# A change to a kernel

A Trainium2 kernel in raw Bass. Each change is traced through the code before it is run; then its result is given, and at the end why.

## The kernel

This version passes the check below. Parts that the changes do not touch are left out, as marked.

~~~python
import math
from contextlib import ExitStack
import numpy as np
import concourse.bass as bass
from concourse import mybir
F32 = mybir.dt.float32
F32R = mybir.dt.float32r
ALU = mybir.AluOpType
ACT = mybir.ActivationFunctionType
AX = mybir.AxisListType
P = 128
EPS = 1e-5
MASKED = 1e37
FLOOR = 1e36
TAKEN = -3e38
SENTINEL = 1e37
NCONST = 15
def apart(eng, passed):
    eng.sem_inc(passed, 1)
def need(eng, sem, value):
    if isinstance(value, int) and value <= 0:
        return
    eng.wait_ge(sem, value)
class Steps:
    def __init__(self, eng, sem, it, per, before=0, per_trip=None):
        self.eng, self.sem, self.per, self.n = eng, sem, per, 0
        self.ranked = {}
        self.base = it * (per if per_trip is None else per_trip) + before
    def inc(self, ins):
        ins.then_inc(self.sem, 1)
        self.n += 1
    def wait(self, n=None):
        self.eng.wait_ge(self.sem, self.base + (self.n if n is None else n))
    def close(self):
        assert self.n == self.per, (self.n, self.per)
def build(nc, a, out):
    B, N, C = a["x"].shape
    NT = N // P
    T = B * NT
    H = 16
    D1 = a["wv1"].shape[1] // H
    TOT = P * NT * (NT + 1) // 2
    OFF = [P * i * (i + 1) // 2 for i in range(NT)]
    SLOTS = H * NT
    E0, _, I0 = a["w1_0"].shape
    E1, _, I1 = a["w1_1"].shape
    with ExitStack() as ctx:
        def sb(name, shape, dt=F32):
            return ctx.enter_context(nc.sbuf_tensor(name, shape, dt))
        def sem(name):
            return ctx.enter_context(nc.semaphore(name))
# ... lines 52 to 68 left out
        rb0 = sb("rb0", [P, E0])
        rw1 = sb("rw1", [P, E1])
        b1t0 = sb("b1t0", [P, E0 * I0 // P])
        b1t1 = sb("b1t1", [P, E1 * I1 // P])
        b2s0 = sb("b2s0", [E0, C])
        b2s1 = sb("b2s1", [E1, C])
        banks = [ctx.enter_context(nc.psum_tensor(f"bank{i}", [P, 512], F32)) for i in range(8)]
        x_loaded = sem("x_loaded")
        const_loaded = sem("const_loaded")
        consts = sem("consts")
        passed = sem("passed")
        CONST_LOADS = [
            (scale_in, a["scale_rows"]), (bo0, a["b_out"].partition_broadcast(P)),
            (bo1, a["b_proj"].partition_broadcast(P)), (bv1, a["b_v"].partition_broadcast(P)),
            (bqk_in, a["b_qk"]), (rw0, a["router_w"]), (rb0, a["router_b"].partition_broadcast(P)),
            (rw1, a["w_router"]), (b1t0, a["b1_0"]), (b1t1, a["b1_1"]), (b2s0, a["b2_0"]),
            (b2s1, a["b2_1"]), (headrow, a["headrow"]),
        ]
        with nc.Block() as block:
            @block.sync
            def _(sp):
                xd = a["x"].rearrange("b (t p) c -> p (b t) c", p=P)
                for q in range(4):
                    sp.dma_start(x_tok[:, q * T // 4:(q + 1) * T // 4, :],
                                 xd[:, q * T // 4:(q + 1) * T // 4, :]).then_inc(x_loaded, 16)
            @block.scalar
            def _(act):
                for dst, src in CONST_LOADS:
                    act.dma_start(dst[:], src).then_inc(const_loaded, 16)
            @block.gpsimd
            def _(pool):
                c = Steps(pool, consts, 0, NCONST)
                for t, v in ((ident, 0.0), (strict, 1.0), (ones, 1.0), (notdiag, 1.0), (pen0, 0.0),
                             (rneg, -1.0), (causal, 0.0)):
                    c.inc(pool.memset(t[:], v))
                c.wait()
                last = slice(N - P, N)
                def select(t, cmp, fill, base, chan, step):
                    c.inc(pool.affine_select(out=t, in_=t, compare_op=cmp, fill=fill, base=base,
                                             pattern=[[step, P]], channel_multiplier=chan))
                select(ident[:], ALU.not_equal, 1.0, 0, 1, -1)
                select(strict[:], ALU.is_gt, 0.0, 0, -1, 1)
                select(notdiag[:], ALU.not_equal, 0.0, 0, 1, -1)
                select(pen0[:, last], ALU.is_gt, MASKED, 0, 1, -1)
                select(rneg[:, last], ALU.is_gt, 0.0, 0, 1, -1)
                select(causal[:, last], ALU.is_ge, -MASKED, 0, 1, -1)
                c.wait()
                pool.wait_ge(const_loaded, 16 * len(CONST_LOADS))
                c.inc(pool.tensor_scalar(scale0[:], scale_in[:], -1.0, None, ALU.mult))
                c.inc(pool.tensor_scalar(bqs[:], bqk_in[:, 0, :], -1.0 / math.sqrt(D1), None, ALU.mult))
                c.wait()
                c.close()
        def attention(layer):
            L1 = layer == 1
            with ExitStack() as at:
                def sbt(name, shape, dt=F32):
                    return at.enter_context(nc.sbuf_tensor(f"{name}{layer}", shape, dt))
                def s_(name):
                    return at.enter_context(nc.semaphore(f"{name}{layer}"))
                UNITS = H if L1 else 4
                PER = H // UNITS
                NCH = H * D1 // P if L1 else 1
                VW = D1 if L1 else 32
                AHEAD = 4
                NP = 8
                LOS = 2 if L1 else 4
                TURN = 8
                BIAS = 4
                EXP = 3
                LAG = 2
                PTB = 4
                OUTS = ((3, (0, 1)), (6, (2, 3))) if L1 else ((3, (0, 1, 2, 3)),)
                V_SLOTS = (18, 22, 26, 30, 42, 46, 50, 54) if L1 else (18, 42)
                XB_SLOT = 54 if L1 else 40
                NV = len(V_SLOTS)
                NO = len(OUTS)
                GROUP = 2 * NT if L1 else SLOTS
                OEV = SLOTS // GROUP
                SUMS = 2 * NT if L1 else PER * NT
                HG = GROUP // NT
                HR = P // HG
                R_T, R_Q, R_K, R_S, R_D, R_TOP, R_PEN, R_ADJ = 9, 10, 11, 12, 16, 20, 59, 60
                NB = 3 + 2 * NT if L1 else 1
                st = sbt("st", [P, T, 6])
                mv = sbt("mv", [P, T, 2])
                ve = sbt("ve", [P, T])
                sd = sbt("sd", [P, T])
                rs = sbt("rs", [P, T])
                xn = sbt("xn", [P, NT, C])
                wq = sbt("wq", [P, UNITS, P])
                wk = sbt("wk", [P, UNITS, P])
                wv = sbt("wv", [P, H * D1 if L1 else C])
                wo = sbt("wo", [P, NCH, C])
                xb_next = sbt("xb_next", [P, N])
                xb = sbt("xb", [P, N])
                q_full = sbt("q_full", [P, N])
                k_full = sbt("k_full", [P, N])
                q_hi = sbt("q_hi", [P, 2, N], F32R)
                q_lo = sbt("q_lo", [P, 2, N], F32R) if L1 else None
                k_st = sbt("k_st", [P, 2, N], F32R)
                q_head = None if L1 else sbt("q_head", [P, 2, N], F32R)
                v_st = sbt("v_st", [P, NT, H * VW])
                probs = sbt("probs", [P, NP, N])
                rowmin = sbt("rowmin", [P, NP])
                rsum = sbt("rsum", [P, 2 * SUMS])
                rinv = sbt("rinv", [P, NT, HG])
                rinv_wide = sbt("rinv_wide", [P, NT, P])
                rb = sbt("spread_inv", [P, N])
                pt = sbt("pt", [P, PTB, N])
                yt = sbt("yt", [P, NCH, N])
                if L1:
                    adj = sbt("adj", [P, TOT])
                    rq_full = sbt("rq_full", [P, N])
                    rk_full = sbt("rk_full", [P, N])
                    rq_hi = sbt("rq_hi", [P, N], F32R)
                    rq_lo = sbt("rq_lo", [P, N], F32R)
                    rk_st = sbt("rk_st", [P, N], F32R)
                    rl = sbt("relu", [P, NT, N])
                    w0 = sbt("w0", [P, NT, N + 8])
                    w1 = sbt("w1", [P, NT, N + 8])
                    top = sbt("top", [P, NT, 8])
                    KEEP = max(1, int(N * 0.2)) - 1
                    PAD = -KEEP % 8
                    ROUNDS = (KEEP + PAD) // 8
                s_bank = banks[0:2]
                t_bank = banks[2:4]
                turn_bank = banks[4]
                n_bank = banks[5]
                o_bank = banks[6:8] if L1 else [banks[6]]
                w_loaded = s_("w_loaded")
                preset = s_("preset")
                dve_step = s_("dve_step")
                var_ready = s_("var_ready")
                root_ready = s_("root_ready")
                xn_ready = s_("xn_ready")
                n_filled = s_("n_filled")
                n_read = s_("n_read")
                xb_ready = s_("xb_ready")
                v_proj = s_("v_proj")
                v_ready = s_("v_ready")
                q_proj = s_("q_proj")
                k_proj = s_("k_proj")
                q_copied = s_("q_copied")
                k_copied = s_("k_copied")
                q_rounded = s_("q_rounded")
                k_rounded = s_("k_rounded")
                lo_ready = s_("lo_ready")
                head_ready = s_("head_ready")
                scores = s_("scores")
# ... lines 218 to 235 left out
                def need(eng, sem, value):
                    if isinstance(value, int) and value <= 0:
                        return
                    eng.wait_ge(sem, value + (sem.name in from_one))
                def start(eng, sems):
                    for sem in sems:
                        eng.sem_inc(sem, 1)
                def unit_at(s):
                    h, i = divmod(s, NT)
                    if i or h % PER:
                        return None
                    return h // PER + (2 if L1 else 1)
                def outs_before(b, s):
                    return (b + s // SLOTS - 1) * NO + sum(o < s % SLOTS for o, _ in OUTS)
                def values_before(b, s):
                    n = (b + s // SLOTS) * NV + NV // 2 + sum(v < s % SLOTS for v in V_SLOTS)
                    return min(n, B * NV) if isinstance(n, int) else n
                def copied_by_dve(m):
                    return m % NT in () if L1 else m % NT == 3
                def pt_wait(eng, b, m):
                    h, i = divmod(m, NT)
                    per = sum(copied_by_dve(j) for j in range(NT))
                    by_dve = sum(copied_by_dve(j) for j in range(i + 1))
                    if copied_by_dve(m):
                        need(eng, pt_dve, (b * H + h) * per + by_dve)
                    else:
                        need(eng, pt_act, (b * H + h) * (NT - per) + i + 1 - by_dve)
                def turn_free(pe, b, s):
                    need(pe, x_ready, outs_before(b, s))
                    need(pe, v_ready, values_before(b, s))
                def pe_q(pe, b, u):
                    if not L1 or u % UNITS == 0:
                        need(pe, xb_ready, b + u // UNITS + 1)
                    need(pe, k_copied, b * UNITS + u)
                    pe.matmul(turn_bank[:], wq[:, u % UNITS, :], xb[:], start=True, stop=True).then_inc(q_proj, 1)
                def pe_k(pe, b, u):
                    need(pe, q_copied, b * UNITS + u + 1)
                    pe.matmul(turn_bank[:], wk[:, u % UNITS, :], xb[:], start=True, stop=True).then_inc(k_proj, 1)
                def pe_value(pe, n, j, units):
                    need(pe, k_copied, units)
# ... lines 276 to 291 left out
                def pe_out(pe, n, part):
                    _, tiles = OUTS[part]
                    need(pe, o_ready, (n + 1) * OEV)
                    need(pe, x_ready, n * NO + part)
                    if not (isinstance(n, int) and n == B - 1):
                        need(pe, k_copied, n * UNITS + unit_after(SLOTS + OUTS[part][0]))
                    for i in tiles:
                        for ch in range(NCH):
                            mm = pe.matmul(turn_bank[:, i * P:(i + 1) * P], yt[:, ch, i * P:(i + 1) * P],
                                           wo[:, ch, :], start=(ch == 0), stop=(ch == NCH - 1))
                    mm.then_inc(out_proj, 1)
                def pe_next_x(pe, n):
                    need(pe, xn_ready, n + 1)
                    need(pe, n_read, n * NB)
                    for i in range(NT):
                        mm = pe.transpose(n_bank[:, i * P:(i + 1) * P], xn[:, i, :], ident[:])
                    mm.then_inc(n_filled, 1)
                def pe_rank_unit(pe, n, k):
                    need(pe, n_read, n * NB + k)
                    w = wq if k == 1 else wk
                    pe.matmul(n_bank[:], w[:, 0, :], xb_next[:], start=True, stop=True).then_inc(n_filled, 1)
                def pe_rank_scores(pe, n, i):
                    need(pe, n_read, n * NB + 3 + i)
                    if i == 0:
                        need(pe, rank_lo, 2 * n + 2)
                    K, rows = P * (i + 1), slice(i * P, (i + 1) * P)
                    pe.matmul(n_bank[:, 0:K], rq_hi[:, rows], rk_st[:, 0:K], start=True, stop=False)
                    pe.matmul(n_bank[:, 0:K], rq_lo[:, rows], rk_st[:, 0:K], start=False, stop=True)\
                        .then_inc(n_filled, 1)
                def pe_decay(pe, n, i):
                    need(pe, n_read, n * NB + 3 + NT + i)
                    need(pe, relu_ready, n * NT + i + 1)
                    diag = slice(P * i, P * (i + 1))
                    mm = pe.matmul(n_bank[:, diag], strict[:], rl[:, i, diag], start=True, stop=True)
                    if i:
                        pe.matmul(n_bank[:, 0:P * i], strict[:], rl[:, i, 0:P * i], start=True, stop=False,
                                  skip_group_check=True)
                    for r in range(i):
                        mm = pe.matmul(n_bank[:, 0:P * (r + 1)], ones[:], rl[:, r, 0:P * (r + 1)],
                                       start=False, stop=(r == i - 1), skip_group_check=True)
                    mm.then_inc(n_filled, 1)
                def pe_score(pe, b, m):
                    h, i = divmod(m, NT)
                    u = h // PER
                    K = P * (i + 1)
                    dst = s_bank[m % 2][:, 0:K]
                    rows = slice(i * P, (i + 1) * P)
                    need(pe, biased, b * SLOTS + m - 1)
                    if i == 0:
                        need(pe, lo_ready, b * UNITS * LOS + LOS * (u + 1))
                    if L1:
                        pe.matmul(dst, q_hi[:, u % 2, rows], k_st[:, u % 2, 0:K], start=True, stop=False)
                        mm = pe.matmul(dst, q_lo[:, u % 2, rows], k_st[:, u % 2, 0:K], start=False, stop=True)
                    else:
                        if i == 0:
                            need(pe, head_ready, b * H + h + 1)
                        mm = pe.matmul(dst, q_head[:, h % 2, rows], k_st[:, u % 2, 0:K], start=True, stop=True)
                    mm.then_inc(scores, 1)
                def pe_transpose(pe, b, s):
                    need(pe, exped, b * SLOTS + s + 1)
                    pt_wait(pe, b, s - 2)
                    for kb in range(s % NT + 1):
                        mm = pe.transpose(t_bank[s % 2][:, kb * P:(kb + 1) * P],
                                          probs[:, s % NP, kb * P:(kb + 1) * P], ident[:])
                    mm.then_inc(transposed, 1)
                def pe_spread(pe, b, n):
                    need(pe, widened, b * OEV + n + 1)
                    need(pe, spread_copied, b * OEV + n)
                    need(pe, o_ready, b * OEV + n)
                    bank = o_bank[(n + 1) % 2] if L1 else banks[7]
                    for i in range(NT):
                        mm = pe.transpose(bank[:, i * P:(i + 1) * P], rinv_wide[:, i, :], ident[:])
                    mm.then_inc(spread, 1)
                def pe_pv(pe, b, s):
                    h, i = divmod(s % SLOTS, NT)
                    pt_wait(pe, b, s)
                    if s % SLOTS == 0:
                        need(pe, v_ready, (b + s // SLOTS) * NV + NV // 2)
                    if s % SLOTS == SLOTS // 2:
                        need(pe, v_ready, (b + 1) * NV)
                    if s % GROUP == 0:
                        need(pe, o_ready, b * OEV + s // GROUP - (1 if L1 else 0))
                        if L1:
                            need(pe, spread_copied, b * OEV + s // GROUP)
                    bank = o_bank[s // GROUP % 2] if L1 else o_bank[0]
                    row = (h % 2) * D1 if L1 else 32 * (h // 4)
                    for kb in range(i + 1):
                        first = kb == 0 and (L1 or (i == 0 and h % 4 == 0))
                        last = kb == i and (L1 or h % 4 == 3)
                        mm = pe.matmul(bank[row:row + VW, i * P:(i + 1) * P],
                                       v_st[:, kb, h * VW:(h + 1) * VW],
                                       pt[:, s % PTB, kb * P:(kb + 1) * P],
                                       start=first, stop=last, skip_group_check=True)
                    mm.then_inc(pv_done, 1)
                def pe_slots(pe, b, slots, last):
                    for s in slots:
                        if s < SLOTS and not last and s >= TURN:
                            if s == R_T:
                                pe_next_x(pe, b + 1)
                            if L1 and s == R_Q:
                                pe_rank_unit(pe, b + 1, 1)
                            if L1 and s == R_K:
                                pe_rank_unit(pe, b + 1, 2)
                            if L1 and R_S <= s < R_S + NT:
                                pe_rank_scores(pe, b + 1, s - R_S)
                            if L1 and R_D <= s < R_D + NT:
                                pe_decay(pe, b + 1, s - R_D)
                        for k, product in ((0, pe_q), (1, pe_k)):
                            u = unit_at(s - k)
                            if s >= k and u is not None and (u < UNITS or not last):
                                if k == 0:
                                    turn_free(pe, b, s)
                                product(pe, b, u)
                        if s in V_SLOTS:
                            j = V_SLOTS.index(s)
                            if j < NV // 2:
                                pe_value(pe, b, j + NV // 2, b * UNITS + min(unit_after(s), UNITS if last else 99))
                            elif not last:
                                pe_value(pe, b + 1, j - NV // 2, b * UNITS + unit_after(s))
                        for part, (o, _) in enumerate(OUTS):
                            if s == SLOTS + o:
                                pe_out(pe, b, part)
                        if s + AHEAD < SLOTS or not last:
                            pe_score(pe, b, s + AHEAD)
                        if 0 <= s and (s < SLOTS or not last):
                            pe_transpose(pe, b, s)
                        if s >= LAG and (s - LAG < SLOTS or not last):
                            pe_pv(pe, b, s - LAG)
                        if s >= 0 and s % GROUP == GROUP - 1 and (s < SLOTS or not last):
                            pe_spread(pe, b, s // GROUP)
                def unit_after(s):
                    h = s // NT
                    return h // PER + (2 if L1 else 1) + 1
                def pe_program(pe):
                    start(pe, (pv_done, spread, out_proj))
                    pe.wait_ge(w_loaded, 64)
                    pe_next_x(pe, 0)
                    if L1:
                        pe_rank_unit(pe, 0, 1)
                        pe_rank_unit(pe, 0, 2)
                        for i in range(NT):
                            pe_rank_scores(pe, 0, i)
                        for i in range(NT):
                            pe_decay(pe, 0, i)
                    for u in range(unit_at(0)):
                        pe_q(pe, 0, u)
                        pe_k(pe, 0, u)
                    for j in range(NV // 2):
                        pe_value(pe, 0, j, unit_at(0))
                    pe_slots(pe, 0, range(-AHEAD, TURN), False)
                    with pe.Fori(0, B - 1) as b:
                        pe_slots(pe, b, range(TURN, SLOTS + TURN), False)
                    pe_slots(pe, B - 1, range(TURN, SLOTS + TURN), True)
                def dve_stats(dve, c):
                    for t in range(T):
                        c.inc(dve.bn_stats(st[:, t, :], x_tok[:, t, :]))
                    c.wait()
                    for t in range(T):
                        c.inc(dve.bn_aggr(mv[:, t, :], st[:, t, :]))
                    c.wait()
                    dve.tensor_scalar(ve[:], mv[:, :, 1], EPS, None, ALU.add).then_inc(var_ready, 1)
                    dve.wait_ge(root_ready, 1)
                    c.inc(dve.reciprocal(rs[:], sd[:]))
                    c.wait()
                def dve_norm(dve, n):
                    need(dve, n_filled, (n - 1) * NB + 1)
                    for i in range(NT):
                        t = bass.ds(n * NT + i, 1)
                        ins = dve.tensor_scalar(xn[:, i, :], x_tok[:, t, :].rearrange("p a c -> p (a c)"),
                                                mv[:, t, 0:1].rearrange("p a c -> p (a c)"), rs[:, t],
                                                ALU.subtract, ALU.mult)
                    ins.then_inc(xn_ready, 1)
                def dve_relu(dve, c, n, i):
                    K = P * (i + 1)
                    need(dve, n_filled, n * NB + 4 + i)
                    dve.scalar_tensor_tensor(out=rl[:, i, 0:K], in0=n_bank[:, 0:K], scalar=0.0,
                                             in1=rneg[:, N - K:N], op0=ALU.min, op1=ALU.mult).then_inc(n_read, 1)
                    need(dve, n_read, n * NB + 4 + i)
                    dve.memset(rl[:, i, 0:1], 0.0).then_inc(relu_ready, 1)
                def dve_decay(dve, c, n, i):
                    K = P * (i + 1)
                    need(dve, n_filled, n * NB + 4 + NT + i)
                    dve.scalar_tensor_tensor(out=w0[:, i, 0:K], in0=n_bank[:, 0:K], scalar=-1.0,
                                             in1=causal[:, N - K:N], op0=ALU.mult, op1=ALU.add).then_inc(n_read, 1)
                RANKING = [(r, i, take) for r in range(ROUNDS) for take in (False, True)
                           for i in range(NT)] if L1 else []
                def dve_rank(dve, c, k):
                    r, i, take = RANKING[k]
                    src = w0 if r == 0 else w1
                    W = P * (i + 1) + PAD
                    if r or take:
                        c.wait(c.ranked[i])
                        apart(dve, passed)
                    if take:
                        c.inc(dve.match_replace(out=w1[:, i, 0:W], in_to_replace=top[:, i, :],
                                                in_values=src[:, i, 0:W], imm_value=TAKEN))
                    else:
                        c.inc(dve.max(top[:, i, :], src[:, i, 0:W]))
                    c.ranked[i] = c.n
                def dve_penalty(dve, c):
                    c.wait()
                    for i in range(NT):
                        K = P * (i + 1)
                        c.inc(dve.tensor_scalar(w1[:, i, 0:K], w1[:, i, 0:K], TAKEN / 2, MASKED, ALU.is_gt, ALU.mult))
                    c.wait()
                    for i in range(NT):
                        blk = w1[:, i, P * i:P * (i + 1)]
                        c.inc(dve.tensor_tensor(blk, blk, notdiag[:], ALU.mult))
                def dve_adj(dve, c, n):
                    need(dve, biased, n * SLOTS)
                    apart(dve, passed)
                    c.wait()
                    for i in range(NT):
                        K = P * (i + 1)
                        c.inc(dve.tensor_tensor(adj[:, OFF[i]:OFF[i] + K], w1[:, i, 0:K], w0[:, i, 0:K], ALU.subtract))
                    c.wait()
                RANK_STEPS = ROUNDS * 2 * NT + 3 * NT if L1 else 0
# ... lines 509 to 523 left out
                def dve_round(dve, b, u):
                    need(dve, q_copied, b * UNITS + u + 1)
                    need(dve, scores, b * SLOTS + (u - 1) * PER * NT)
                    dve.tensor_copy(q_hi[:, u % 2, :], q_full[:]).then_inc(q_rounded, 1)
                def dve_head(dve, b, h):
                    need(dve, lo_ready, (b * UNITS + h // PER + 1) * LOS)
                    need(dve, scores, b * SLOTS + (h - 1) * NT)
                    dve.tensor_scalar(q_head[:, h % 2, :], q_hi[:, h // PER % 2, :].bitcast(F32),
                                      headrow[:, h % PER:h % PER + 1], None, ALU.mult).then_inc(head_ready, 1)
                def dve_bias(dve, b, m):
                    K = P * (m % NT + 1)
                    k = m % NP
                    need(dve, scores, b * SLOTS + m + 1)
                    need(dve, transposed, b * SLOTS + m - NP + 1)
                    apart(dve, passed)
                    bias = adj[:, OFF[m % NT]:OFF[m % NT] + K] if L1 else pen0[:, N - K:N]
                    dve.tensor_tensor_reduce(probs[:, k, 0:K], s_bank[m % 2][:, 0:K], bias, 1.0, FLOOR,
                                             ALU.add, ALU.min, rowmin[:, k:k + 1]).then_inc(biased, 1)
                def dve_copy(dve, b, s):
                    K = P * (s % NT + 1)
                    need(dve, transposed, b * SLOTS + s + 1)
                    need(dve, pv_done, b * SLOTS + s + 1 - PTB)
                    dve.tensor_copy(pt[:, s % PTB, 0:K], t_bank[s % 2][:, 0:K]).then_inc(pt_dve, 1)
                def dve_invert(dve, c, b, g):
# ... lines 548 to 552 left out
                    else:
                        need(dve, spread, b * OEV)
                        c.inc(dve.tensor_scalar(src, src, 0.5, None, ALU.max))
                        c.wait()
                        dst = rinv[:, :, g * PER:(g + 1) * PER]
                    dve.reciprocal(dst, src.rearrange("p (h i) -> p i h", i=NT)).then_inc(inverted, 1)
                    if (g + 1) * SUMS % GROUP == 0:
                        need(dve, inverted, b * (SLOTS // SUMS) + g + 1)
                        dve.tensor_copy(rinv_wide[:].rearrange("p i (h r) -> p i h r", r=HR),
                                        rinv[:].unsqueeze(3).to_broadcast([P, NT, HG, HR])).then_inc(widened, 1)
                def dve_outputs(dve, b, n):
                    need(dve, pv_done, b * SLOTS + (n + 1) * GROUP)
                    need(dve, spread_copied, b * OEV + n + 1)
                    need(dve, out_proj, b * NO)
                    dve.tensor_tensor(yt[:, n, :], o_bank[n % len(o_bank)][:], rb[:], ALU.mult).then_inc(o_ready, 1)
                def dve_add(dve, c, n, part):
                    _, tiles = OUTS[part]
                    need(dve, out_proj, n * NO + part + 1)
                    k = len(tiles)
                    xs = x_tok[:, bass.ds(n * NT + tiles[0], k), :]
                    o = turn_bank[:, tiles[0] * P:(tiles[-1] + 1) * P].rearrange("p (t c) -> p t c", c=C)
                    c.inc(dve.tensor_tensor(xs, xs, o, ALU.add))
                    c.wait()
                    bo = bo1 if L1 else bo0
                    dve.tensor_tensor(xs, xs, bo[:].unsqueeze(1).to_broadcast([P, k, C]), ALU.add).then_inc(x_ready, 1)
                def dve_slots(dve, c, b, slots, last):
                    for s in slots:
                        for part, (o, _) in enumerate(OUTS):
                            if s == SLOTS + o + 1:
                                dve_add(dve, c, b, part)
                        if not last and L1 and s == R_ADJ:
                            dve_adj(dve, c, b + 1)
                        if s + BIAS >= 0 and (s + BIAS < SLOTS or not last):
                            dve_bias(dve, b, s + BIAS)
                        if s == TURN and not last:
                            dve_norm(dve, b + 1)
                        u = unit_at(s - 1)
                        if s >= 1 and u is not None and (u < UNITS or not last):
                            dve_round(dve, b, u)
                        if not L1 and s >= 0 and s % NT == 1 and (s // NT + 2 < H or not last):
                            dve_head(dve, b, s // NT + 2)
                        if s >= 0 and copied_by_dve(s) and (s < SLOTS or not last):
                            dve_copy(dve, b, s)
                        if s >= GROUP and s % GROUP == LAG:
                            dve_outputs(dve, b, s // GROUP - 1)
                        if s - 1 in V_SLOTS:
                            j = V_SLOTS.index(s - 1)
                            if j < NV // 2:
                                dve_value(dve, b, j + NV // 2)
                            elif not last:
                                dve_value(dve, b + 1, j - NV // 2)
                        if 0 <= s < SLOTS and s % SUMS == SUMS - 2:
                            dve_invert(dve, c, b, s // SUMS)
                        if s >= SLOTS and s % SUMS == SUMS - 2 and not last:
                            dve_invert(dve, c, b + 1, s % SLOTS // SUMS)
                        if not last and L1 and s >= TURN:
                            if R_S <= s < R_S + NT:
                                dve_relu(dve, c, b + 1, s - R_S)
                            if R_D <= s < R_D + NT:
                                dve_decay(dve, c, b + 1, s - R_D)
                            if s == R_TOP:
                                need(dve, n_read, (b + 2) * NB)
                                apart(dve, passed)
                            for k in range(len(RANKING)):
                                if s == R_TOP + k * (R_PEN - R_TOP) // len(RANKING):
                                    dve_rank(dve, c, k)
                            if s == R_PEN:
                                dve_penalty(dve, c)
                def dve_program(dve):
                    start(dve, (x_ready, o_ready, inverted))
                    if L1:
                        for i in range(NT):
                            K = P * (i + 1)
# ... lines 626 to 635 left out
                    if L1:
                        for i in range(NT):
                            dve_relu(dve, c, 0, i)
                        for i in range(NT):
                            dve_decay(dve, c, 0, i)
                    for u in range(unit_at(0)):
                        dve_round(dve, 0, u)
                    if not L1:
                        dve_head(dve, 0, 0)
                        dve_head(dve, 0, 1)
                    for j in range(NV // 2):
                        dve_value(dve, 0, j)
                    if L1:
# ... lines 649 to 653 left out
                        dve_adj(dve, c, 0)
                    dve_slots(dve, c, 0, range(-AHEAD, TURN), False)
                    c.close()
                    tail = NO + (0 if L1 else SLOTS // SUMS)
# ... lines 658 to 663 left out
                    c = Steps(dve, dve_step, B - 1, tail, head, per)
                    dve_slots(dve, c, B - 1, slots, True)
                    c.close()
                def act_next_x(act, n):
                    need(act, n_filled, n * NB + 1)
                    need(act, v_proj, n * NV - NV // 2)
                    need(act, xb_ready, n)
                    act.activation(xb_next[:], n_bank[:], ACT.Copy).then_inc(n_read, 1)
                def act_rank_q(act, n):
                    need(act, n_filled, n * NB + 2)
                    act.activation(rq_full[:], n_bank[:], ACT.Identity, bias=bqs[:, 0:1],
                                   scale=-1.0 / math.sqrt(D1)).then_inc(n_read, 1)
                    need(act, n_read, n * NB + 2)
                    act.activation(rq_hi[:], rq_full[:], ACT.Copy).then_inc(rank_q, 1)
                def act_rank_k(act, n):
                    need(act, n_filled, n * NB + 3)
                    act.activation(rk_full[:], n_bank[:], ACT.Identity, bias=bqk_in[:, 1, 0:1]).then_inc(n_read, 1)
                    need(act, n_read, n * NB + 3)
                    act.activation(rk_st[:], rk_full[:], ACT.Copy).then_inc(rank_k, 1)
                def act_q(act, b, u):
                    g = b * UNITS + u
                    need(act, q_proj, g + 1)
                    need(act, lo_ready, g * LOS)
                    if L1:
                        act.activation(q_full[:], turn_bank[:], ACT.Identity, bias=bqs[:, u % UNITS:u % UNITS + 1],
                                       scale=-1.0 / math.sqrt(D1)).then_inc(q_copied, 1)
                    else:
                        act.activation(q_full[:], turn_bank[:], ACT.Copy,
                                       scale=scale0[:, u % UNITS:u % UNITS + 1]).then_inc(q_copied, 1)
                def act_k(act, b, u):
                    g = b * UNITS + u
                    need(act, k_proj, g + 1)
                    if L1:
                        act.activation(k_full[:], turn_bank[:], ACT.Identity,
                                       bias=bqk_in[:, 1, u % UNITS:u % UNITS + 1]).then_inc(k_copied, 1)
                    else:
                        act.activation(k_full[:], turn_bank[:], ACT.Copy).then_inc(k_copied, 1)
                    need(act, k_copied, g + 1)
                    need(act, scores, b * SLOTS + (u - 1) * PER * NT)
                    act.activation(k_st[:, u % 2, :], k_full[:], ACT.Copy).then_inc(k_rounded, 1)
                def act_exp(act, b, m):
                    K = P * (m % NT + 1)
                    k, r = m % NP, m % (2 * SUMS)
                    need(act, biased, b * SLOTS + m + 1)
                    if m % SUMS == 0:
                        need(act, inverted, b * (SLOTS // SUMS) + m // SUMS - 1)
                    act.activation(probs[:, k, 0:K], probs[:, k, 0:K], ACT.Exp, bias=rowmin[:, k:k + 1],
                                   scale=-1.0, accum_out=rsum[:, r:r + 1]).then_inc(exped, 1)
                def act_copy(act, b, s):
                    K = P * (s % NT + 1)
                    need(act, transposed, b * SLOTS + s + 1)
                    need(act, pv_done, b * SLOTS + s + 1 - PTB)
                    act.activation(pt[:, s % PTB, 0:K], t_bank[s % 2][:, 0:K], ACT.Copy).then_inc(pt_act, 1)
                def act_spread(act, b, n):
                    need(act, spread, b * OEV + n + 1)
                    need(act, o_ready, b * OEV + n)
                    bank = o_bank[(n + 1) % 2] if L1 else banks[7]
                    act.activation(rb[:], bank[:], ACT.Copy).then_inc(spread_copied, 1)
                def act_slots(act, b, slots, last):
                    for s in slots:
                        if not last and s >= TURN:
                            if s == R_T:
                                act_next_x(act, b + 1)
                            if L1 and s == R_Q:
                                act_rank_q(act, b + 1)
                            if L1 and s == R_K:
                                act_rank_k(act, b + 1)
                        if s + EXP >= 0 and (s + EXP < SLOTS or not last):
                            act_exp(act, b, s + EXP)
                        if s >= 0 and not copied_by_dve(s) and (s < SLOTS or not last):
                            act_copy(act, b, s)
                        for k, step in ((0, act_q), (1, act_k)):
                            u = unit_at(s - k)
                            if s >= k and u is not None and (u < UNITS or not last):
                                step(act, b, u)
                        if s >= 0 and s % GROUP == GROUP - 1 and (s < SLOTS or not last):
                            act_spread(act, b, s // GROUP)
                def act_program(act):
                    start(act, (spread_copied,))
                    need(act, var_ready, 1)
                    act.activation(sd[:], ve[:], ACT.Sqrt).then_inc(root_ready, 1)
                    act_next_x(act, 0)
                    if L1:
                        act_rank_q(act, 0)
                        act_rank_k(act, 0)
                    for u in range(unit_at(0)):
                        act_q(act, 0, u)
                        act_k(act, 0, u)
                    act_slots(act, 0, range(-AHEAD, TURN), False)
                    with act.Fori(0, B - 1) as b:
                        act_slots(act, b, range(TURN, SLOTS + TURN), False)
                    act_slots(act, B - 1, range(TURN, SLOTS + TURN), True)
                def pool_xb(pool, n):
                    need(pool, n_read, n * NB + 1)
                    need(pool, k_proj, n * UNITS)
                    need(pool, v_proj, n * NV)
                    apart(pool, passed)
                    pool.tensor_copy(xb[:], xb_next[:]).then_inc(xb_ready, 1)
                    need(pool, xb_ready, n + 1)
                def pool_rank_lo(pool, n):
                    need(pool, rank_q, n + 1)
                    pool.tensor_tensor(rq_lo[:], rq_full[:], rq_hi[:].bitcast(F32), ALU.subtract).then_inc(rank_lo, 1)
                    need(pool, rank_lo, 2 * n + 1)
                    need(pool, rank_k, n + 1)
                    pool.tensor_tensor(rk_st[64:P, :], rk_full[64:P, :], rk_st[64:P, :].bitcast(F32),
                                       ALU.subtract).then_inc(rank_lo, 1)
                    need(pool, rank_lo, 2 * n + 2)
                def pool_unit(pool, b, u):
                    lo = (b * UNITS + u) * LOS
                    k = u % 2
                    need(pool, q_rounded, b * UNITS + u + 1)
                    if L1:
                        pool.tensor_tensor(q_lo[:, k, :], q_full[:], q_hi[:, k, :].bitcast(F32),
                                           ALU.subtract).then_inc(lo_ready, 1)
                    else:
                        pool.tensor_tensor(q_hi[64:P, k, :], q_full[64:P, :], q_hi[64:P, k, :].bitcast(F32),
                                           ALU.subtract).then_inc(lo_ready, 1)
                    need(pool, k_rounded, b * UNITS + u + 1)
                    for n, rows in enumerate([slice(64, P)] if L1 else [slice(32, 64), slice(96, P)]):
                        need(pool, lo_ready, lo + n + 1)
                        pool.tensor_tensor(k_st[rows, k, :], k_full[rows, :], k_st[rows, k, :].bitcast(F32),
                                           ALU.subtract).then_inc(lo_ready, 1 + n)
                    need(pool, lo_ready, lo + LOS)
                def pool_slots(pool, b, slots, last):
                    for s in slots:
                        if not last and s >= TURN:
                            if L1 and s == R_K:
                                pool_rank_lo(pool, b + 1)
                            if s == XB_SLOT:
                                pool_xb(pool, b + 1)
                        u = unit_at(s)
                        if s >= 0 and u is not None and (u < UNITS or not last):
                            pool_unit(pool, b, u)
                def pool_program(pool):
                    pool_xb(pool, 0)
                    if L1:
                        pool_rank_lo(pool, 0)
                    for u in range(unit_at(0)):
                        pool_unit(pool, 0, u)
                    pool_slots(pool, 0, range(0, TURN), False)
                    with pool.Fori(0, B - 1) as b:
                        pool_slots(pool, b, range(TURN, SLOTS + TURN), False)
                    pool_slots(pool, B - 1, range(TURN, SLOTS + TURN), True)
                with nc.Block() as block:
                    @block.sync
                    def _(sp):
                        for dst, name in ((wq, "wq"), (wk, "wk"), (wv, "wv"), (wo, "wo")):
                            sp.dma_start(dst[:], a[f"{name}{layer}"]).then_inc(w_loaded, 16)
                        sp.wait_ge(w_loaded, 64)
                    @block.tensor
                    def _(pe):
                        pe_program(pe)
                    @block.vector
                    def _(dve):
                        dve_program(dve)
                    @block.scalar
                    def _(act):
                        act_program(act)
                    @block.gpsimd
                    def _(pool):
                        pool_program(pool)
        def experts(layer):
            E, I, TOPK = (E0, I0, 4) if layer == 0 else (E1, I1, 1)
# ... lines 827 to 830 left out
            NF = I // P
            PADW = 8 - TOPK
            RW = E + PADW
            CH = T * P // 512
            TC = T // CH
            w1d, w2d = a[f"w1_{layer}"], a[f"w2_{layer}"]
            with ExitStack() as at:
                def sbt(name, shape, dt=F32):
                    return at.enter_context(nc.sbuf_tensor(f"m{layer}_{name}", shape, dt))
                def s_(name):
                    return at.enter_context(nc.semaphore(f"m{layer}_{name}"))
# ... lines 842 to 894 left out
                def act_rounds(f):
                    return f % 2 == 0
                ROUND_D = sum(not act_rounds(f) for f in range(NF))
# ... lines 898 to 911 left out
                def pe_second(pe, e, u, k):
                    n = e * CH + k
                    need(pe, lo_ready, (n + 1) * NF)
                    need(pe, acc, n - 1)
                    for i in range(TC):
                        dst = o_bank[k % 2][:, i * P:(i + 1) * P]
                        rows = slice(i * P, (i + 1) * P)
                        for f in range(NF):
                            pe.matmul(dst, hid_hi[:, k % 2, f, rows], w2_hi[:, u, f, :], start=(f == 0), stop=False)
                            pe.matmul(dst, hid_hi[:, k % 2, f, rows], w2_lo[:, u, f, :], start=False, stop=False)
                            mm = pe.matmul(dst, hid_lo[:, k % 2, f, rows], w2_hi[:, u, f, :], start=False, stop=(f == NF - 1))
                    mm.then_inc(expert_out, 1)
                def pe_pair(pe, t, last):
                    for u in range(2):
                        e = t * 2 + u
                        for k in range(CH):
                            if k < CH - 1:
                                pe_first(pe, e, u, k + 1)
                            elif u == 0:
                                pe_first(pe, e + 1, 1, 0)
                            elif not last:
                                pe_first(pe, e + 1, 0, 0)
                            pe_second(pe, e, u, k)
# ... lines 935 to 988 left out
                def dve_acc(dve, e, u, k):
                    n = e * CH + k
                    need(dve, expert_out, n + 1)
                    if not isinstance(n, int) or n >= CH:
                        need(dve, acc, n - CH + 1)
                    for i in range(TC):
                        tile = TC * k + i
                        ins = dve.scalar_tensor_tensor(
                            out=x_tok[:, tile, :], in0=o_bank[k % 2][:, i * P:(i + 1) * P],
                            scalar=comb[:, tile, bass.ds(e, 1)], in1=x_tok[:, tile, :],
                            op0=ALU.mult, op1=ALU.add)
                    ins.then_inc(acc, 1)
                def dve_pair(dve, t, last):
                    for u in range(2):
                        e = t * 2 + u
                        for k in range(CH):
                            if k < CH - 1:
                                dve_low(dve, e, u, k + 1)
                            elif u == 0:
                                dve_low(dve, e + 1, 1, 0)
                            elif not last:
                                dve_low(dve, e + 1, 0, 0)
                            dve_acc(dve, e, u, k)
                def dve_program(dve):
# ... lines 1013 to 1018 left out
                    c.wait()
                    c.inc(dve.tensor_scalar(ve[:], mv[:, :, 1], EPS, None, ALU.add))
                    c.wait()
                    dve.sem_inc(var_ready, 1)
# ... lines 1023 to 1068 left out
                    step.wait()
                    step.inc(dve.tensor_scalar(pk[:, :, 0:E], pk[:, :, 0:E], 0.0, None, ALU.is_lt))
                    step.wait()
                    step.inc(dve.tensor_tensor(comb[:], pr[:, :, 0:E], pk[:, :, 0:E], ALU.mult))
# ... lines 1073 to 1115 left out
                def act_pair(act, t):
                    for u in range(2):
                        for k in range(CH):
                            act_hidden(act, t * 2 + u, u, k)
                def act_program(act):
                    act.wait_ge(var_ready, 1)
                    act.activation(sd[:], ve[:], ACT.Sqrt).then_inc(root_ready, 1)
                    for q in range(CH):
                        act.wait_ge(xnt_ready, q + 1)
                        act.activation(xt[:, q * 512:(q + 1) * 512], banks[6 + q % 2][:], ACT.Copy).then_inc(xt_ready, 1)
                    act.wait_ge(shifted, 1)
                    act.activation(pr[:, :, 0:E], lg[:], ACT.Exp).then_inc(router_exp, 1)
                    act_pair(act, 0)
                    with act.Fori(1, E // 2) as t:
                        act_pair(act, t)
                def pool_split(pool, e, u, t):
                    need(pool, weights[u], 32 * (t + 1))
                    need(pool, expert_out, (e - 1) * CH)
                    n = e * 4
                    for step, (hi, lo, raw) in enumerate(((w1_hi[:, u, :], w1_lo[:, u, :], w1s[:, u, :]),
                                                          (w2_hi[:, u], w2_lo[:, u], w2s[:, u]))):
                        apart(pool, passed)
                        pool.tensor_copy(hi, raw).then_inc(w_split, 1)
                        need(pool, w_split, n + 2 * step + 1)
                        pool.tensor_tensor(lo, raw, hi.bitcast(F32), ALU.subtract).then_inc(w_split, 1)
                        need(pool, w_split, n + 2 * step + 2)
                with nc.Block() as block:
                    @block.sync
                    def _(sp):
                        for u in range(2):
                            sp.dma_start(w1s[:, u, :], w1d[u]).then_inc(weights[u], 16)
                            sp.dma_start(w2s[:, u, :, :], w2d[u].rearrange("(f p) c -> p f c", p=P)).then_inc(weights[u], 16)
                        with sp.Fori(0, E // 2 - 1) as t:
                            for u in range(2):
                                sp.wait_ge(w_split, (t * 2 + u + 1) * 4)
                                e = bass.ds(t * 2 + 2 + u, 1)
                                sp.dma_start(w1s[:, u, :], w1d[e].rearrange("e p i -> p (e i)")).then_inc(weights[u], 16)
                                sp.dma_start(w2s[:, u, :, :], w2d[e].rearrange("e (f p) c -> p (e f) c", p=P)).then_inc(weights[u], 16)
                    @block.tensor
                    def _(pe):
                        pe_program(pe)
                    @block.vector
                    def _(dve):
                        dve_program(dve)
                    @block.scalar
                    def _(act):
                        act_program(act)
                    @block.gpsimd
                    def _(pool):
                        for u in range(2):
                            pool_split(pool, u, u, 0)
                        with pool.Fori(1, E // 2) as t:
                            for u in range(2):
                                pool_split(pool, t * 2 + u, u, t)
# ... lines 1170 to 1176 left out
            def _(sp):
                sp.dma_start(out.rearrange("b (t p) c -> p (b t) c", p=P), x_tok[:]).then_inc(stored, 16)
                sp.wait_ge(stored, 16)
def kernel(**inputs):
# ... lines 1181 to 1184 left out
    C = x.shape[-1]
    H = i["L0_attn_scale"].shape[0]
    d0 = C // H
    D1 = i["L1_attn_W_attn"].shape[0] // 3 // H
    def four(w):
        return np.repeat(w.reshape(C, 4, 1, 4 * d0), 4, axis=2).reshape(C, 4, 128)
    def two(w):
        return np.repeat(w.T.reshape(C, H, 1, D1), 2, axis=2).reshape(C, H, 2 * D1)
    wqkv = i["L0_attn_w_qkv"]
    wa, ba = i["L1_attn_W_attn"], i["L1_attn_b_attn"]
    M = H * D1
# ... lines 1196 to 1199 left out
    arrays = {
# ... lines 1201 to 1203 left out
        "scale_rows": np.tile(np.repeat(scale.T, d0, axis=0), (4, 1)),
# ... lines 1205 to 1211 left out
    for n in (0, 1):
        E, _, F = i[f"L{n}_ffn_w1"].shape
# ... lines 1214 to 1219 left out
    aps = {k[3:]: nc.dram_tensor(k, v.shape, mybir.dt.from_np(v.dtype), kind="ExternalInput").ap()
           for k, v in arrays.items()}
    out = nc.dram_tensor("out_x", x.shape, mybir.dt.from_np(x.dtype), kind="ExternalOutput").ap()
# ... lines 1223 to 1226 left out
~~~

## The check

Each version is built for the chip and then run in the instruction-level simulator with its race detector on. The run must end, and the outputs must be finite and agree with the reference within bounds. A version can fail by a data race, a semaphore race, a deadlock, NaN or inf, wrong values, a read of memory that it has not written, or a refusal by the build. The simulator fills memory that was never written with NaN and refuses most reads of bytes that still belong to an earlier tile.

## Change 1, to the kernel above

~~~diff
--- before.py
+++ after.py
@@ -133,8 +133,8 @@
                 NP = 8
                 LOS = 2 if L1 else 4
                 TURN = 8
-                BIAS = 4
-                EXP = 3
+                BIAS = 3
+                EXP = 2
                 LAG = 2
                 PTB = 4
                 OUTS = ((3, (0, 1)), (6, (2, 3))) if L1 else ((3, (0, 1, 2, 3)),)
~~~

### Trace

1. The diff has one hunk with two constants. `BIAS = 4` becomes 3: DVE issues `dve_bias` for row block s+3 rather than s+4 in slot s. This touches `s_bank`, `probs`, `rowmin`, `adj`/`pen0` and the semaphore `biased`. `EXP = 3` becomes 2: ACT issues `act_exp` for s+2 rather than s+3. This touches `probs`, `rsum` and `exped`. No shape, bank or allocation changes.

2. Constants: the slot tables and `OUTS` tiles 0 to 3 fit NT = 4, so SLOTS = 16 * 4 = 64. TURN = 8, AHEAD = 4, LAG = 2, NP = 8. The prologue runs slots -4..7, the Fori body runs 8..71, and the last batch runs 8..71 with `last`.

3. Does each row block still get exactly one bias and one exp? Prologue biases: s+3 >= 0 from s = -3, giving m = 0..10. A loop trip gives m = 11..74, where 64..74 belong to the next batch and match its 0..10. The last batch stops at m = 63. Exps: prologue 0..9, trip 10..73, last 10..63. Coverage is complete. Since 64 is a multiple of NP and 2*SUMS, the `m % NP` and rsum columns stay aligned too.

4. Does the score/bias pair still advance? `need(pe, biased, b * SLOTS + m - 1)`: PE slot s issues score s+4 and needs s+3 biases, the last being bias s+2 from DVE slot s-1. DVE slot s bias s+3 needs `scores` s+4, met by PE slot s-1. First trips: score 0 and score 1 need nothing (values -1 and 0), bias 0 follows score 0, score 2 needs one bias. It advances, and each s_bank is read before its rewrite.

5. Does the `probs` ring hold? Bias m waits `transposed` >= m-7; for slot 20, m = 23, that is 16, reached in PE slot 15. Exp 22 in ACT slot 20 waits for 23 biases, reached in DVE slot 19. Transpose 20 waits `exped` 21, reached in ACT slot 18. Those waits close the data hazards, with a smaller lead.

6. Layer 0 extras: `dve_copy` at s = 3 needs `transposed` 4 from PE slot 3, whose score 7 needs only bias 5 from DVE slot 2. `dve_head` at s = 1 makes head 2 and needs `scores` 4, met by PE slot -1. `dve_invert` at slot 14 concerns exps 0..15; exp 15 now issues in ACT slot 13, and its bias in DVE slot 12. The lines giving its exact wait are left out, but a wait for those exps can be met. Layer 0 shows no stall.

7. Are there other places that count on biases being already issued? `dve_adj`, in layer 1, has `need(dve, biased, n * SLOTS)`, protecting `adj` from being overwritten while batch n-1 still reads it. It is called as `if not last and L1 and s == R_ADJ: dve_adj(dve, c, b + 1)`, R_ADJ = 60. That call stands ahead of `dve_bias(dve, b, s + BIAS)` in the same slot.

8. Run trip b = 0. On entering slot 60, DVE has issued biases through slot 59. Before the change that was 59 + 4 = 63, a count of 64. Now it is 59 + 3 = 62, a count of 63. `dve_adj(dve, c, 1)` waits `biased` >= 64. Could `from_one` shift this? It could only add one to the requirement; the printed `start` calls do not name `biased` either way.

9. Who else increments `biased`? Only the `.then_inc(biased, 1)` in `dve_bias`, on the same DVE queue. Bias 63 is issued in slot 60 after the wait. The DVE instruction stream is in order, so the wait blocks the instruction that would satisfy it: 63 forever. ACT then stalls at exp 63, and PE at score 65, which needs 64 biases.

10. Does an earlier call escape this? The prologue calls `dve_adj(dve, c, 0)`, whose value is 0, so `need` returns without a wait. The `last` pass skips the call. The loop `Fori(0, B - 1)` reaches it on its first trip for any batch count above one; B itself is not printed, though the pipelined batch loop presumes several.

11. Weighing: ring reuse and bank reuse stay ordered by their semaphores, and layer 0 should finish. In layer 1 the DVE waits on its own later bias, on every schedule. The forecast is a hang in slot 60 of the first loop trip.

Verdict before the run: it deadlocks (chance of passing: 3 in 100).

### Result

The version deadlocked.

~~~text
DeadlockException: Deadlock detected!
simulate(): machine quiescent with 12 timeline(s) still parked — deadlock:
  Core 0: DVE waits for an instruction of its own.
  The program has branches, so an instruction said to be still to come may never run.
  Core 0: DVE is stuck at I-10358 (EventSemaphore, just before kernel.py:506): biased1 (Sem187) is 63 and must be >= 64. DVE I-16311 (ISA, kernel.py:540) adds 1 on each pass of its loop, and DVE is stuck in that loop at I-10358; 116 more instructions would add to it.
  Core 0: PE is stuck at I-7659 (Matmult, kernel.py:343): biased1 (Sem187) is 63 and must be >= 64. DVE I-16311 (ISA, kernel.py:540) adds 1 on each pass of its loop, and DVE is stuck in that loop at I-10358; 116 more instructions would add to it.
  Core 0: PL is stuck at I-12329 (TensorTensor, kernel.py:776): q_rounded1 (Sem182) is 17 and must be >= 18. DVE I-9298 (TensorCopy, kernel.py:527) adds 1 on each pass of its loop
~~~

## Trying a fix

Steps 7 to 9 found it: DVE sits in `dve_adj` with `biased1` at 63 of 64, ahead of its own slot-60 `dve_bias`, and PE wants the same 64. With `BIAS = 3`, `R_ADJ = 60` is one slot early. The message is cut after Pool's `q_rounded1` line.

~~~diff
--- before.py
+++ after.py
@@ -148,5 +148,5 @@
                 HG = GROUP // NT
                 HR = P // HG
-                R_T, R_Q, R_K, R_S, R_D, R_TOP, R_PEN, R_ADJ = 9, 10, 11, 12, 16, 20, 59, 60
+                R_T, R_Q, R_K, R_S, R_D, R_TOP, R_PEN, R_ADJ = 9, 10, 11, 12, 16, 20, 59, 61
                 NB = 3 + 2 * NT if L1 else 1
                 st = sbt("st", [P, T, 6])
~~~

At slot 61 DVE has issued biases through 63, so 64 is reachable. `dve_adj` still precedes bias 64, the first reader of the next batch's `adj`, and follows `dve_penalty` of slot 59. The step count per trip is unchanged. Printed waits of `dve_invert`, `dve_round` and `dve_outputs` point to earlier slots or, in `dve_invert`, to its own instruction just before the wait. The remaining risk lies in left-out lines and in a fault that the hang hid, which looks small. Chance of passing: 93 in 100.

The patched version passed the check.

The pass confirms that `R_ADJ = 61` lets the run end with both shorter leads kept; it was not run on a chip. The patch cures the fault: the wait keeps its count of 64, which is now reached before it. It puts one more slot between `dve_penalty` and `dve_adj`, which still comes just ahead of bias 64. The constant is still fixed by hand, so another `BIAS` would need it recomputed. No other printed line needs mending.

## Why change 1 failed

The rule comes from the code: a semaphore wait must not precede, on its own queue, the increment it needs. What protected these lines before the change was arithmetic alone: with `BIAS = 4`, 59 + 4 = 63 is the last row block of the batch, so slot 60 was exactly `SLOTS - BIAS`, the first at which the wait could be met.

A chip would hang too (not run): the Trainium skill's PSUM page calls VectorE's queue strict FIFO, and its page on debugging hangs lists unsatisfiable waits as a cause.

The trace in hindsight. The forecast was right. Step 8 decided it with its count, and step 9 tied the missing increment to the same queue. The message settles step 8's doubt over `from_one`: the demand is 64, with no added one. It also settles step 10's doubt over B, since DVE is stuck inside its loop, and it fits step 9's score 65 waiting for 64. Step 6 on `dve_invert` rested partly on left-out lines; the stall carries layer 1 semaphores, so layer 0 did not stop the run, and the patched version passed.

To carry over. When a software-pipeline lead such as `BIAS` is changed, recompute every fixed slot whose wait counts that stage's increments, and check that the last needed increment is issued before the wait when both sit on one queue.
